# Two mixture-of-experts feed-forward layers around a multi-head attention layer

A Trainium2 kernel in raw Bass, and a series of changes to it. Each change is traced through the code, then its result is given.

The residual stream stays in SBUF as `x_res`, eight tiles of 128 tokens, while a feed-forward phase, an attention phase and a second feed-forward phase update it. In a feed-forward phase the tensor engine runs the shared layer and the routed experts as three-term products of high and low parts, and the scalar engine copies results out of the PSUM banks and applies the activations. The vector engine makes low parts, does the routing and adds `shared_out(j)` and `add(j)` into `x_res`; GpSimd scatters expert rows to `yd`, and they come back into `y_buf(j)`, which borrows `xn` and `rows`. Attention loops over eight pairs of heads, the tensor, scalar and vector engines each following a fixed list of items. Counting semaphores such as `s_add`, `s_dnv`, `s_y` and `s_bo` order everything, including one vector instruction after another.

## The inputs

The reference program's inputs, by name, type and shape:

~~~text
L0_attn_x: float32 [4, 256, 256]
L0_attn_W_Q: float32 [16, 256, 128]
L0_attn_W_K: float32 [16, 256, 128]
L0_attn_W_V: float32 [16, 256, 128]
L0_attn_W_O: float32 [16, 128, 256]
L0_attn_b_Q: float32 [16, 128]
L0_attn_b_K: float32 [16, 128]
L0_attn_b_V: float32 [16, 128]
L0_attn_b_O: float32 [256]
L0_ffn_gate_w: float32 [8, 256]
L0_ffn_w1: float32 [8, 352, 256]
L0_ffn_w2: float32 [8, 256, 176]
L0_ffn_shared_gate_up_w: float32 [1408, 256]
L0_ffn_shared_down_w: float32 [256, 704]
L0_ffn_shared_gate_w: float32 [1, 256]
~~~

## The kernel

This version passes the check below. Parts that the changes do not touch are left out, as marked.

~~~python
import numpy as np
import concourse.bass as bass
from concourse import mybir
from contextlib import ExitStack
FP32 = mybir.dt.float32
FP32R = mybir.dt.float32r
BF16 = mybir.dt.bfloat16
I32 = mybir.dt.int32
ALU = mybir.AluOpType
ACT = mybir.ActivationFunctionType
AX = mybir.AxisListType
P = 128
BATCH, SEQ, D = 4, 256, 256
TOK = BATCH * SEQ
NT = TOK // P
KD = D // P
HALF = 512
NE = 8
TOP_K = 2
IM = 176
IC = IM // 2
ISH = 704
SC = -(-ISH // P)
LASTW = ISH - (SC - 1) * P
assert 2 * LASTW == P
CH = 2 * KD * P
WGU = 2 * KD * ISH
STW = 3 * D
NG = NE + 1
NH, DH = 16, 128
NP = NH // 2
NM = TOP_K * NT + NE - 1
VOID = -(-NM // NT) * NT
AHEAD = 2
INV_AT = 4
ADDS = (0, 0, 0, 0, 1, 1)
OUT_LAG = 5
NST = 4
EPS = 1e-5
IGNORE = -100000.0
BIG = 3.0e38
INV_SCALE = 1.0 / float(np.sqrt(np.float32(DH)))
POOL_JOBS_FIRST = (1, 4, 5, 6, 7, 8, 9, 10, 11)
POOL_JOBS_SECOND = (1, 4)
POOL_LATE = (13, 15, 17, 19)
CUTS_FIRST = (3, 4, 6, 8, 10, 12, 19, 21)
CUTS_SECOND = (0, 1, 2, 4, 5, 6, 7, 8)
XN_OUT = (1, 3)
R1 = 8
C_ID = 0
C_DESC = C_ID + P
C_M128 = C_DESC + NE
C_LT = C_M128 + NT
C_MI = C_LT + NE * NE
C_MP = C_MI + NM
C_P = C_MP + NM
C_J = C_P + 1
C_VOID = C_J + TOP_K * NT
C_EPS = C_VOID + NM
C_NH = C_EPS + NT
C_ZERO = C_NH + NT
C_U = C_ZERO + 1
C_ONE = C_U + P
C_COL = C_ONE + P
C_MASK = C_COL + P
C_N = C_MASK + 3 * P
def constants():
# ... lines 68 to 83 left out
    c[:, C_J:C_J + TOP_K * NT] = VOID + np.arange(TOP_K * NT)
    c[:, C_VOID:C_VOID + NM] = P * np.arange(NM) + r[:, None]
    c[:, C_COL:C_COL + P] = r
    c[:, C_EPS:C_EPS + NT] = EPS
    c[:, C_NH:C_NH + NT] = -0.5
    return c
def macaron(nc, x_in, consts, wgate, wgu, wd, w1, w2, wqkv, wo, bqkv, bo, out):
    ctx = ExitStack()
    with ctx:
        def sbuf(name, shape, dt=FP32, stack=ctx):
            return stack.enter_context(nc.sbuf_tensor(name, shape, dt))
        def sem(name):
            return ctx.enter_context(nc.semaphore(name))
        xd = nc.dram_tensor("x_normed", (TOK, D), FP32, kind="Internal").ap()
        yd = nc.dram_tensor("y_by_token", (VOID * P + TOP_K * TOK, D), FP32, kind="Internal").ap()
# ... lines 99 to 115 left out
        bank = [ctx.enter_context(nc.psum_tensor(f"bank{b}", [P, HALF], FP32)) for b in range(8)]
        ident = cst[:, C_ID:C_ID + P]
        Y_BUF = (2, 3, 0, 1, 4, 5, 2, 3)
        s_y = [sem(f"s_y{b}") for b in range(6)]
        y_in = [0] * 6
        QKV = 3 * KD * 2 * DH
# ... lines 122 to 138 left out
        def split_matmuls(pe, psum, lhs, rhs, first, last):
            pe.matmul(psum, lhs[0], rhs[0], start=first, stop=False)
            pe.matmul(psum, lhs[0], rhs[1], start=False, stop=False)
            return pe.matmul(psum, lhs[1], rhs[0], start=False, stop=last)
        HT = NT // 2
        def norm_sems(tag):
            return {n: sem(f"{n}_{tag}") for n in ("stats", "mv", "rstd", "xn", "xt", "xth", "xtl")}
        def norm_stats(dve, s, half, loaded=None):
            for j in range(half * HT, (half + 1) * HT):
                if loaded is not None:
                    dve.wait_ge(loaded[j // 2], 16)
                dve.bn_stats(stats[:, j, :], x_res[:, j, :]).then_inc(s["stats"], 1)
            for j in range(half * HT, (half + 1) * HT):
                dve.wait_ge(s["stats"], j + 1)
                dve.bn_aggr(mv[:, j, :], stats[:, j, :]).then_inc(s["mv"], 1)
        def norm_rstd(pool, s, half):
            js = slice(half * HT, (half + 1) * HT)
            pool.wait_ge(s["mv"], (half + 1) * HT)
            pool.tensor_tensor(rstd[:, js], mv[:, js, 1], cst[:, C_EPS:C_EPS + HT], ALU.add).then_inc(s["rstd"], 1)
            pool.wait_ge(s["rstd"], 2 * half + 1)
            pool.tensor_tensor(rstd[:, js], rstd[:, js], cst[:, C_NH:C_NH + HT], ALU.pow).then_inc(s["rstd"], 1)
        def norm_apply(dve, s, half):
            dve.wait_ge(s["rstd"], 2 * half + 2)
            for j in range(half * HT, (half + 1) * HT):
                dve.tensor_scalar(xn[:, j, :], x_res[:, j, :], mv[:, j, 0:1], rstd[:, j:j + 1],
                                  ALU.subtract, ALU.mult).then_inc(s["xn"], 1)
        def norm_turn(pe, s, half, banks):
            pe.wait_ge(s["xn"], (half + 1) * HT)
            for k in range(KD):
                for j in range(HT):
# ... lines 169 to 171 left out
        def norm_high(act, s, half, banks):
            for k in range(KD):
                act.wait_ge(s["xt"], KD * half + k + 1)
                act.activation(xT_h[:, k, half * HALF:(half + 1) * HALF], bank[banks[k]][:, :],
                               ACT.Copy).then_inc(s["xth"], 1)
        def norm_low(dve, s, half, banks):
            cols = slice(half * HALF, (half + 1) * HALF)
            for k in range(KD):
                dve.wait_ge(s["xth"], KD * half + k + 1)
                dve.tensor_tensor(xT_l[:, k, cols], bank[banks[k]][:, :], xT_h[:, k, cols].bitcast(FP32),
                                  ALU.subtract).then_inc(s["xtl"], 1)
        def norm_wait(pe, s, half):
            pe.wait_ge(s["xth"], KD * (half + 1))
            pe.wait_ge(s["xtl"], KD * (half + 1))
        norm1, norm2, norm3 = norm_sems("norm1"), norm_sems("norm2"), norm_sems("norm3")
        def ffn(tag, first, n, after):
            loc = ExitStack()
            with loc:
                def sb(name, shape, dt=FP32):
                    return sbuf(f"{name}_{tag}", shape, dt, loc)
# ... lines 192 to 297 left out
                def lows(q, pool_side):
                    return sum((r in by_pool) == pool_side for r in range(q + 1))
                def wait_low(eng, q):
                    if lows(q, False):
                        eng.wait_ge(s_wl, lows(q, False))
                    if lows(q, True):
                        eng.wait_ge(s_wlp, lows(q, True))
                def flat(ap):
                    return ap.rearrange("p a b -> p (a b)") if len(ap.shape) == 3 else ap
                def job_high(act, q):
                    src, high, _ = jobs[q]
                    act.wait_ge(s_stage[q % NST], 16 * (q // NST + 1))
                    rows, cols = flat(high).shape
                    act.activation(flat(high), stage[q % NST][0:rows, 0:cols], ACT.Copy).then_inc(s_wh, 1)
# ... lines 312 to 317 left out
                def y_buf(j):
                    b = Y_BUF[j]
                    return xn[:, 2 * b:2 * b + 2, :] if b < 4 else rows[:, 2 * (b - 4):2 * (b - 4) + 2, :]
                def y_count(j):
                    return 16 * (y_in[Y_BUF[j]] + 1 + Y_BUF[:j].count(Y_BUF[j]))
# ... lines 323 to 325 left out
                def attention_high(act, t):
                    if t == 0:
                        act.wait_ge(s_wraw, 16)
                    cols = slice(t * (QKV // 3), (t + 1) * (QKV // 3))
                    act.activation(area_h[:, cols], w_raw[:, cols], ACT.Copy).then_inc(s_qh, 2)
# ... lines 331 to 340 left out
                def _(sp):
                    if first:
                        xv = x_in.rearrange("(j p) d -> p j d", p=P)
                        def load_x(j):
                            sp.dma_start(x_res[:, j:j + 2, :], xv[:, j:j + 2, :]).then_inc(s_x[j // 2], 16)
                        load_x(0)
                        sp.dma_start(cst[:, 0:C_U], consts[:, 0:C_U]).then_inc(s_cst, 16)
                        load_x(2)
                        sp.dma_start(wg_raw, wgate).then_inc(s_gate_in, 16)
                    for q, (src, high, _) in enumerate(jobs):
# ... lines 351 to 354 left out
                        if first and q == 0:
                            for j in range(HT, NT, 2):
                                load_x(j)
                            sp.dma_start(cst[:, C_U:C_N], consts[:, C_U:C_N]).then_inc(s_cst2, 16)
                        if q in XN_OUT:
                            j = XN_OUT.index(q) * HT
                            sp.wait_ge(n["xn"], j + HT)
                            sp.dma_start(xd.rearrange("(j p) d -> p j d", p=P)[:, j:j + HT, :],
                                         xn[:, j:j + HT, :]).then_inc(s_xd, 16)
                    if after:
                        wait_low(sp, len(jobs) - 1)
# ... lines 366 to 375 left out
                    if not first:
                        ov = out.rearrange("(j p) d -> p j d", p=P)
                        for j in range(NT):
                            sp.wait_ge(s_add, TOP_K * (j + 1))
                            sp.wait_ge(s_dnv, j + 1)
                            sp.dma_start(ov[:, j, :], x_res[:, j, :]).then_inc(s_out, 16)
                        sp.wait_ge(s_out, 16 * NT)
                @block.gpsimd
# ... lines 384 to 399 left out
                    def scatter(m):
                        pool.wait_ge(s_ye, m + 1)
                        pool.indirect_dma_start(
                            yd, bass.IndirectOffsetOnAxis(ap=place[:, m:m + 1], axis=0),
                            ye[m % 2], None).then_inc(s_yst[m % 2], 16)
# ... lines 405 to 423 left out
                    def logits_out(half):
                        act.wait_ge(s_lgt, half + 1)
                        for a in range(2):
                            act.activation(lgT[2 * half + a][0:NG, :], bank[6][0:NG, a * D:(a + 1) * D],
                                           ACT.Copy).then_inc(s_lgt_sb, 1)
# ... lines 429 to 437 left out
                    def width(c):
                        return P if c % SC < SC - 1 else LASTW
                    def shared_high(c):
                        act.wait_ge(s_hm, c + 1)
                        w = width(c)
                        act.activation(hT_h[0:w, c % SC, :], hs[c % 2][0:w, :], ACT.Copy).then_inc(s_hh, 1)
                    def gate_exps():
                        act.wait_ge(s_route, R1)
                        act.activation(gates[:, 0, :], best2[:, :], ACT.Exp).then_inc(s_exp, 1)
                        act.activation(gates[:, 1, :], lg[:, :, NE], ACT.Exp, scale=-1.0).then_inc(s_exp, 1)
# ... lines 448 to 472 left out
                    def tile_high(m, b):
                        act.wait_ge(s_tx, m + 1)
                        act.activation(xeT_h[b][:, :], bank[b][:, 0:KD * P], ACT.Copy).then_inc(s_txh, 1)
                    def inner_high(m, b):
                        act.wait_ge(s_th, m + 1)
                        act.activation(heT_h[b][:, :], bank[4 + b][0:IC, 0:2 * P], ACT.Copy).then_inc(s_thh, 1)
                    def inner_silu(m, b):
                        act.wait_ge(s_eu, m + 1)
                        act.activation(he[b][:, :], bank[2 + b][:, 0:IM], ACT.Silu).then_inc(s_es, 1)
                    def tile_out(m, q, b, guard=True):
                        act.wait_ge(s_ed, m + 1)
                        if guard:
                            act.wait_ge(s_yst[b], 16 * q)
                        act.activation(ye[b][:, :], bank[6 + b][:, 0:D], ACT.Copy).then_inc(s_ye, 1)
                    def step(m, q, b, guard=True):
                        tile_high(m + 1, 1 - b)
                        inner_silu(m, b)
                        inner_high(m - 1, 1 - b)
                        tile_out(m - 2, q - 1, b, guard)
# ... lines 492 to 518 left out
                def _(dve):
                    steps = [0]
                    def link(ins):
                        steps[0] += 1
                        ins.then_inc(s_route, 1)
                        dve.wait_ge(s_route, steps[0])
                    def wide(ap):
                        return ap.unsqueeze(2).to_broadcast([P, NT, NE])
                    desc = cst[:, C_DESC:C_DESC + NE].unsqueeze(1).to_broadcast([P, NT, NE])
                    def route():
# ... lines 529 to 541 left out
                        link(dve.tensor_tensor(sel[:, 1], sc[:, :, :], wide(lead[:, :]), ALU.is_equal))
                        dve.tensor_tensor(assigned[:, 0:NT, :], sel[:, 0], sel[:, 1], ALU.add).then_inc(s_assigned, 1)
                    def shared_mul(c):
                        dve.wait_ge(s_silu, c + 1)
                        if c % SC < SC - 1:
                            dve.tensor_tensor(hs[c % 2][:, :], hs[c % 2][:, :], bank[2 * (c % 2) + 1][:, :],
                                              ALU.mult).then_inc(s_hm, 1)
                        else:
                            dve.tensor_tensor(hs[c % 2][0:LASTW, :], hs[c % 2][0:LASTW, :],
                                              bank[2 * (c % 2)][0:LASTW, :], ALU.mult).then_inc(s_hm, 1)
                    def shared_low(c):
                        dve.wait_ge(s_hh, c + 1)
                        w = P if c % SC < SC - 1 else LASTW
                        dve.tensor_tensor(hT_l[0:w, c % SC, :], hs[c % 2][0:w, :],
                                          hT_h[0:w, c % SC, :].bitcast(FP32), ALU.subtract).then_inc(s_hl, 1)
                    def shared_out(j):
                        dve.wait_ge(s_dn, j + 1)
                        dve.scalar_tensor_tensor(x_res[:, j, :], bank[6 + j % 2][:, 0:D], gates_r[:, 1, j:j + 1],
                                                 x_res[:, j, :], ALU.mult, ALU.add).then_inc(s_dnv, 1)
                    def slots():
                        dve.wait_ge(s_rank, 1)
                        rank = bank[5][:, 0:(NT + 1) * NE].rearrange("p (a b) -> p a b", b=NE)
                        link(dve.tensor_tensor(cmp[:, :, :], wide(rank[:, NT, :]),
                                               cst[:, C_M128:C_M128 + NT].unsqueeze(1).to_broadcast([P, NE, NT]),
                                               ALU.is_gt))
                        link(dve.tensor_reduce(tiles_of[:, :], cmp[:, :, :], op=ALU.add, axis=AX.X))
                        link(dve.tensor_tensor(cmp[:, :, :], tiles_of[:, :].unsqueeze(1).to_broadcast([P, NE, NE]),
                                               cst[:, C_LT:C_LT + NE * NE].rearrange("p (a b) -> p a b", a=NE),
                                               ALU.mult))
                        link(dve.tensor_reduce(base[:, :], cmp[:, :, :], op=ALU.add, axis=AX.X))
                        link(dve.scalar_tensor_tensor(slot[:, :, :],
                                                      base[:, :].unsqueeze(1).to_broadcast([P, NT, NE]), float(P),
                                                      rank[:, 0:NT, :], ALU.mult, ALU.add))
                        link(dve.tensor_tensor(sel[:, :, :, :].rearrange("p t a b -> p t (a b)"),
                                               sel[:, :, :, :].rearrange("p t a b -> p t (a b)"),
                                               flat(slot[:, :, :]).unsqueeze(1).to_broadcast([P, TOP_K, NT * NE]),
                                               ALU.mult))
                        dve.tensor_reduce(slot_f[:, :], sel[:, :, :, :].rearrange("p t a b -> p (t a) b"),
                                          op=ALU.add, axis=AX.X).then_inc(s_route, 1)
                        steps[0] += 1
                        dve.wait_ge(s_route, steps[0])
# ... lines 583 to 587 left out
                        dve.wait_ge(s_slot, 2)
                        link(dve.tensor_tensor(tile_hot[:, :, :], slot_tile[:, :].unsqueeze(2).to_broadcast(copies),
                                               cst[:, C_MP:C_MP + NM].unsqueeze(1).to_broadcast(copies),
                                               ALU.is_equal))
                        dve.tensor_scalar(token_hot[:, :, 0, :], tile_hot[:, :, :], cst[:, C_P:C_P + 1], None,
                                          ALU.mult).then_inc(s_hot, 1)
                        dve.tensor_tensor(token_hot[:, :, 1, :], tile_hot[:, :, :],
                                          cst[:, C_J:C_J + TOP_K * NT].unsqueeze(2).to_broadcast(copies),
                                          ALU.mult).then_inc(s_hot, 1)
                    def rows_of_slots():
                        dve.wait_ge(s_slot, 3)
                        copies = [P, TOP_K * NT, P]
                        dve.tensor_tensor(row_hot, slot_row[:, :].unsqueeze(2).to_broadcast(copies),
                                          cst[:, C_COL:C_COL + P].unsqueeze(1).to_broadcast(copies),
                                          ALU.is_equal).then_inc(s_hot, 1)
                        dve.wait_ge(s_hot, 2)
                        link(dve.tensor_tensor(end[:, :], base[:, :], tiles_of[:, :], ALU.add))
                        link(dve.tensor_tensor(tile_cmp[0:1, :, :],
                                               cst[0:1, C_MI:C_MI + NM].unsqueeze(2).to_broadcast([1, NM, NE]),
                                               end[0:1, :].unsqueeze(1).to_broadcast([1, NM, NE]), ALU.is_ge))
                        link(dve.tensor_reduce(tile_f[0:1, :], tile_cmp[0:1, :, :], op=ALU.add, axis=AX.X))
                        dve.tensor_scalar(tile_e[0:1, :], tile_f[0:1, :], float(NE - 1), None,
                                          ALU.min).then_inc(s_expert, 1)
                    def tokens():
                        dve.wait_ge(s_inv, 1)
                        code = bank[5][:, NM:2 * NM]
                        link(dve.scalar_tensor_tensor(tok_f, code, 0.0, cst[:, C_VOID:C_VOID + NM],
                                                      ALU.is_equal, ALU.mult))
                        link(dve.tensor_tensor(tok_f, bank[5][:, 0:NM], tok_f, ALU.add))
                        link(dve.scalar_tensor_tensor(place[:, :], code, float(P), tok_f, ALU.mult, ALU.add))
                        dve.tensor_scalar(tok_i[:, :], place[:, :], TOK - 1, None,
                                          ALU.bitwise_and).then_inc(s_tok, 1)
                    def weights():
                        dve.wait_ge(s_exp, 2)
                        link(dve.tensor_scalar(gates_r[:, :, :], gates[:, :, :], 1.0, None, ALU.add))
                        link(dve.reciprocal(gates_r[:, :, :], gates_r[:, :, :]))
                        link(dve.tensor_scalar(gates_r[:, :, :], gates_r[:, :, :], 0.5, None, ALU.mult))
                        link(dve.tensor_tensor(cw2[:, :], gates[:, 0, :], gates_r[:, 0, :], ALU.mult))
                    def lows_of(qs):
                        for q in qs:
                            if q not in by_pool:
                                job_low(dve, q, s_wl)
                    if first:
                        norm_stats(dve, n, 0, s_x)
                        norm_apply(dve, n, 0)
                        norm_stats(dve, n, 1, s_x)
                        dve.wait_ge(s_gh, 1)
                        dve.tensor_tensor(flat(wg_l[:, :, :]), wg_raw, flat(wg_h[:, :, :]).bitcast(FP32),
                                          ALU.subtract).then_inc(s_gl, 1)
                        lows_of(before[0:1])
                        norm_low(dve, n, 0, (0, 1))
                        lows_of(before[1:])
                        dve.wait_ge(s_cst2, 16)
                        dve.tensor_copy(rank_w[:, :, :].rearrange("p a b -> p (a b)"),
                                        cst[:, C_U:C_ONE + P]).then_inc(s_rw, 1)
                    else:
                        norm_stats(dve, n, 1)
                    dve.memset(assigned[:, NT, :], 0.0).then_inc(s_rw, 1)
                    norm_apply(dve, n, 1)
                    lows_of(late_of[0])
                    shared_mul(0)
# ... lines 649 to 654 left out
                    for c in range(2, SC):
# ... lines 656 to 658 left out
                        if c == 3:
                            rows_of_slots()
                        if c == INV_AT:
                            tokens()
                        if c < SC - 1:
# ... lines 664 to 666 left out
                    for j in range(NT // 2):
                        some = -(-len(late_of[SC - 1]) // (NT // 2))
                        lows_of(late_of[SC - 1][some * j:some * (j + 1)])
                        shared_out(j)
                    for c in range(SC, SC + AHEAD):
                        shared_mul(c)
                        lows_of(late_of[c])
                        shared_low(c)
                    def tile_low(m, b):
                        dve.wait_ge(s_txh, m + 1)
                        dve.tensor_tensor(xeT_l[b][:, :], bank[b][:, 0:KD * P], xeT_h[b][:, :].bitcast(FP32),
                                          ALU.subtract).then_inc(s_txl, 1)
                    def inner_low(m, b):
                        dve.wait_ge(s_thh, m + 1)
                        dve.tensor_tensor(heT_l[b][:, :], bank[4 + b][0:IC, 0:2 * P], heT_h[b][:, :].bitcast(FP32),
                                          ALU.subtract).then_inc(s_thl, 1)
                    def inner_mul(m, b):
                        dve.wait_ge(s_es, m + 1)
                        dve.tensor_tensor(he[b][:, :], he[b][:, :], bank[2 + b][:, IM:2 * IM],
                                          ALU.mult).then_inc(s_em, 1)
                    tile_low(0, 0)
                    tile_low(1, 1)
# ... lines 689 to 697 left out
                    inner_mul(m, 1)
                    inner_low(m - 1, 0)
                    inner_mul(m + 1, 0)
                    inner_low(m, 1)
                    inner_low(m + 1, 0)
                    def add(j):
                        dve.wait_ge(s_y[Y_BUF[j]], y_count(j))
                        for t in range(TOP_K):
                            g = TOP_K * j + t
                            if g:
                                dve.wait_ge(s_add, g)
                            w = gates_r[:, 0, j:j + 1] if t == 0 else cw2[:, j:j + 1]
                            dve.scalar_tensor_tensor(x_res[:, j, :], y_buf(j)[:, t, :], w, x_res[:, j, :],
                                                     ALU.mult, ALU.add).then_inc(s_add, 1)
                    dve.wait_ge(s_dnv, NT // 2)
                    added = 0
                    for c in range(SC + AHEAD, 2 * SC):
                        shared_mul(c)
                        shared_low(c)
                        if after and c >= 2 * SC - 3:
                            attention_low(dve, c - (2 * SC - 3))
                        for _ in range(ADDS[c - SC]):
                            add(added)
                            added += 1
                    for j in range(added, NT // 2):
                        add(j)
                        if j == NT // 2 - 2:
                            shared_out(NT // 2)
                            shared_out(NT // 2 + 1)
                    if after:
                        dve.wait_ge(s_add, NT)
                        norm_stats(dve, after, 0)
                    for j in (NT - 2, NT - 1):
                        shared_out(j)
                    dve.wait_ge(s_dnv, NT)
                    for j in range(NT // 2, NT):
                        add(j)
                        if after and j == NT // 2:
                            norm_apply(dve, after, 0)
                    if after:
                        norm_low(dve, after, 0, (4, 5))
                @block.tensor
                def _(pe):
                    if first:
                        pe.wait_ge(s_cst, 16)
                        norm_turn(pe, n, 0, (0, 1))
                        norm_wait(pe, n, 0)
                        pe.wait_ge(s_gh, 1)
                        pe.wait_ge(s_gl, 1)
                    def logits(half):
                        if half:
                            pe.wait_ge(s_lgt_sb, 2)
                        toks = slice(half * HALF, (half + 1) * HALF)
                        for k in range(KD):
                            last = split_matmuls(pe, bank[6][:, :], (wg_h[:, k, :], wg_l[:, k, :]),
                                                 (xT_h[:, k, toks], xT_l[:, k, toks]), k == 0, k == KD - 1)
                        last.then_inc(s_lgt, 1)
                    def shared_up(c):
                        half, ch = divmod(c, SC)
                        if c >= 2:
                            pe.wait_ge(s_hm, c - 1)
                        if first and c < SC - 1:
                            pe.wait_ge(s_wh, c + 1)
                            wait_low(pe, c)
# ... lines 762 to 769 left out
                    def shared_down(half):
                        for j0 in (4 * half, 4 * half + 2):
                            for cs in (range(SC - 1), range(SC - 1, SC)):
                                for j in (j0, j0 + 1):
                                    if j % 4 >= 2 and cs[0] == 0:
                                        pe.wait_ge(s_dnv, j - 1)
                                    toks = slice((j % 4) * P, (j % 4 + 1) * P)
                                    for c in cs:
# ... lines 778 to 794 left out
                    for j in range(NT):
                        last = pe.transpose(bank[4][:, j * NG:(j + 1) * NG],
                                            lgT[j // 2][0:NG, (j % 2) * P:(j % 2 + 1) * P],
                                            cst[0:NG, C_ID:C_ID + NG])
                    last.then_inc(s_logits, 1)
                    shared_up(2)
# ... lines 801 to 829 left out
                    def expert(reg):
                        return pe.snap(reg, min_val=0, max_val=NE - 1)
                    def next_experts(m):
                        pe.reg_mov(e_down, e_turn)
                        pe.reg_mov(e_turn, e_up)
                        pe.reg_load(e_up, tile_e[0:1, bass.ds(m, 1)])
# ... lines 836 to 876 left out
                    pe.wait_ge(s_expert, 1)
                    pe.wait_ge(s_dnv, NT // 2)
                    for reg in (e_up, e_turn):
                        pe.reg_load(reg, tile_e[0:1, 0:1])
# ... lines 881 to 911 left out
        def attention():
            loc = ExitStack()
            with loc:
                def sb(name, shape, dt=FP32):
                    return sbuf(f"{name}_a", shape, dt, loc)
# ... lines 917 to 922 left out
                NS = 5
# ... lines 924 to 949 left out
                U = 2 * BATCH
                PROJ = 12
                ORDER = ("A0 A1 O3 A2 A3 V0 S0 V1 S1 B0 S2 B1 S3 T0 B2 M0 T1 B3 M1 T2 V2 S4 M2 S5 "
                         "T3 V3 M3 S6 T4 S7 M4 T5 O0 M5 T6 O1 M6 T7 O2 M7").split()
                ACT_ORDER = ("A0 A2 V0 E0 E1 B0 E2 T0 E3 B2 Z0 T1 Z1 T2 V2 Z2 E4 T3 E5 Z3 T4 E6 Z4 T5 E7 Z5 "
                             "T6 Z6 T7 Z7").split()
                DVE_ORDER = ("A1 O3 A3 K0 V1 K1 R0 K2 B1 R1 K3 R2 L0 R3 B3 L1 K4 L2 K5 R4 V3 L3 K6 R5 K7 L4 R6 "
                             "O0 L5 R7 O1 L6 L7 O2").split()
                BANKED = [item for item in ORDER if item[0] in "ABVO"]
                BANK = {item: at % 2 for at, item in enumerate(BANKED)}
                ON_ACT = [item for item in ACT_ORDER if item[0] in "ABV"]
                ON_DVE = [item for item in DVE_ORDER if item[0] in "ABV"]
                PROJECTED = [item for item in ORDER if item[0] in "ABV"]
                ZB = (2, 7)
                def unit(u):
                    return u // 2, u % 2
# ... lines 966 to 968 left out
                def _(sp):
                    sp.dma_start(bo_sb[:, :], bo.partition_broadcast(P)).then_inc(s_bo, 16)
                    with sp.Fori(1, NP) as i:
                        sp.wait_ge(s_ql, i)
# ... lines 973 to 975 left out
                PIECE = QKV // 6
                zero = cst[:, C_ZERO:C_ZERO + 1]
                @block.gpsimd
                def _(pool):
                    def w_flat(t):
                        return t[:, :, :, :].rearrange("p a b c -> p (a b c)")
                    def o_flat(t):
                        return t[:, :, :].rearrange("p a b -> p (a b)")
                    def split_qkv(i, c):
# ... lines 985 to 989 left out
                        pool.tensor_tensor(w_flat(w_h)[:, cols], w_raw[:, cols], zero.to_broadcast([P, PIECE]),
                                           ALU.add).then_inc(s_qh, 1)
                        pool.wait_ge(s_qh, 6 * i + c + 1)
                        ins = pool.tensor_tensor(w_flat(w_l)[:, cols], w_raw[:, cols],
# ... lines 994 to 997 left out
                    def body(i, more):
# ... lines 999 to 1001 left out
                        pool.tensor_tensor(o_flat(wo_h), wo_raw, zero.to_broadcast([P, 2 * D]),
                                           ALU.add).then_inc(s_woh, 1)
                        pool.wait_ge(s_woh, i + 1)
                        pool.tensor_tensor(o_flat(wo_l), wo_raw, o_flat(wo_h).bitcast(FP32),
                                           ALU.subtract).then_inc(s_wol, 1)
                        for u in range(U):
                            pool.wait_ge(s_rr, U * i + u + 1)
                            b = u % NS
                            pool.tensor_tensor(s[b][:, 0:P], s[b][:, 0:P],
                                               rr[:, b, 0:1].to_broadcast([P, P]), ALU.mult).then_inc(s_p, 1)
                            pool.tensor_tensor(s[b][:, P:3 * P], s[b][:, P:3 * P],
                                               rr[:, b, 1:2].to_broadcast([P, 2 * P]), ALU.mult).then_inc(s_p, 1)
                            if more != "last" and u >= 2:
                                split_qkv(i + 1, u - 2)
                    body(0, "first")
# ... lines 1017 to 1028 left out
                    def proj(i, item):
                        act.wait_ge(s_proj, PROJ * i + PROJECTED.index(item) + 1)
                        src = bank[BANK[item]][:, :]
                        x = int(item[1])
                        if item[0] == "V":
                            act.activation(proj_out(item), src, ACT.Copy).then_inc(s_pa, 1)
                        else:
                            act.activation(proj_out(item), src, ACT.Identity,
                                           bias=bias[:, x // 2, x % 2:x % 2 + 1]).then_inc(s_pa, 1)
# ... lines 1038 to 1043 left out
                    def turned(i, u):
                        act.wait_ge(s_pt, U * i + u + 1)
                        act.activation(pT[u % 2][:, :], bank[5 + u % 2][:, 0:3 * P], ACT.Copy).then_inc(s_ptv, 1)
                    def z_high(i, u):
                        bt, h = unit(u)
                        act.wait_ge(s_z, U * i + u + 1)
                        act.activation(zT_h[:, h, bt * SEQ:(bt + 1) * SEQ], bank[ZB[u % 2]][:, 0:SEQ], ACT.Identity,
                                       bias=bias[:, 2, h:h + 1]).then_inc(s_zh, 1)
                    def body(i, order):
                        act.wait_ge(s_bp, i + 1)
                        for item in order:
                            kind, x = item[0], int(item[1])
                            if kind in "ABV":
                                proj(i, item)
                            else:
                                {"E": exps, "T": turned, "Z": z_high}[kind](i, x)
                    norm_high(act, n, 1, (5, 6))
                    body(0, ACT_ORDER)
                    with act.Fori(1, NP) as i:
                        body(i, ACT_ORDER)
                    norm_high(act, norm3, 0, (3, 4))
                @block.vector
                def _(dve):
                    norm_stats(dve, n, 1)
                    dve.wait_ge(s_b, 16)
                    dve.tensor_copy(bias[:, :, :], bias_all[:, :, 0:2]).then_inc(s_bp, 1)
                    norm_apply(dve, n, 1)
                    norm_low(dve, n, 1, (5, 6))
                    dve.wait_ge(s_bo, 16)
                    dve.wait_ge(n["xn"], NT)
                    for j in range(NT):
                        last = dve.tensor_tensor(x_res[:, j, :], x_res[:, j, :], bo_sb[:, :], ALU.add)
                    last.then_inc(s_bo, 1)
                    dve.wait_ge(s_bo, 17)
                    def proj(i, item):
                        dve.wait_ge(s_proj, PROJ * i + PROJECTED.index(item) + 1)
                        src = bank[BANK[item]][:, :]
                        x = int(item[1])
                        if item[0] == "V":
                            dve.tensor_copy(proj_out(item), src).then_inc(s_pv, 1)
                        else:
                            dve.tensor_scalar(proj_out(item), src, bias[:, x // 2, x % 2:x % 2 + 1], None,
                                              ALU.add).then_inc(s_pv, 1)
                    def masked(i, u):
                        b = u % NS
                        at = U * i + u
                        dve.wait_ge(s_sc, at + 1)
                        dve.scalar_tensor_tensor(s[b][:, :], bank[3 + u % 2][:, 0:3 * P], -INV_SCALE,
                                                 cst[:, C_MASK:C_MASK + 3 * P], ALU.mult, ALU.max).then_inc(s_sm, 1)
                        dve.wait_ge(s_sm, at + 1)
                        for t, cols in ((0, slice(0, P)), (1, slice(P, 3 * P))):
                            dve.tensor_reduce(mn[:, b, t:t + 1], s[b][:, cols], op=ALU.min,
                                              axis=AX.X).then_inc(s_mn, 1)
                    def recip(i, u):
                        b = u % NS
                        dve.wait_ge(s_e, 2 * (U * i + u + 1))
                        dve.reciprocal(rr[:, b, :], rs[:, b, :]).then_inc(s_rr, 1)
                    def z_low(i, u):
                        bt, h = unit(u)
                        cols = slice(bt * SEQ, (bt + 1) * SEQ)
                        dve.wait_ge(s_zh, U * i + u + 1)
                        dve.scalar_tensor_tensor(zT_l[:, h, cols], bank[ZB[u % 2]][:, 0:SEQ],
                                                 bias[:, 2, h:h + 1], zT_h[:, h, cols].bitcast(FP32),
                                                 ALU.add, ALU.subtract).then_inc(s_zl, 1)
                    def added(i, bt):
                        dve.wait_ge(s_o, BATCH * i + bt + 1)
                        r = x_res[:, 2 * bt:2 * bt + 2, :].rearrange("p a b -> p (a b)")
                        dve.tensor_tensor(r, r, bank[BANK[f"O{bt}"]][:, :], ALU.add).then_inc(s_ov, 1)
                    def body(i, fresh=False):
                        dve.wait_ge(s_bp, i + 1)
                        for item in DVE_ORDER:
                            kind, x = item[0], int(item[1])
                            if kind in "ABV":
                                proj(i, item)
                            elif item == "O3":
                                if not fresh:
                                    added(i - 1, x)
                            else:
                                if item == "O2":
                                    dve.wait_ge(s_zl, U * (i + 1))
                                {"K": masked, "R": recip, "L": z_low, "O": added}[kind](i, x)
                    def next_bias(i):
                        dve.tensor_copy(bias[:, :, :], bias_all[:, :, bass.ds(2 * i + 2, 2)]).then_inc(s_bp, 1)
                    body(0, True)
                    next_bias(0)
                    with dve.Fori(1, NP - 1) as i:
                        body(i)
                        next_bias(i)
                    body(NP - 1)
                    norm_stats(dve, norm3, 0)
                    added(NP - 1, BATCH - 1)
                    norm_apply(dve, norm3, 0)
                    norm_low(dve, norm3, 0, (3, 4))
                @block.tensor
                def _(pe):
                    def bank_free(i, item, fresh):
                        at = BANKED.index(item)
                        if fresh and at < 2:
                            return
                        if fresh and BANKED[at - 2] == "O3":
                            at -= 2
                        prior = BANKED[at - 2]
# ... lines 1146 to 1152 left out
                    def projected(i, *items):
                        pe.wait_ge(s_pa, (PROJ // 2) * i + max(ON_ACT.index(x) + 1 for x in items if x in ON_ACT))
                        pe.wait_ge(s_pv, (PROJ // 2) * i + max(ON_DVE.index(x) + 1 for x in items if x in ON_DVE))
                    def proj(i, item, fresh):
                        kind, x = item[0], int(item[1])
                        b = bank[BANK[item]]
                        bank_free(i, item, fresh)
                        if kind == "V":
                            for j in range(2):
                                toks = slice((2 * x + j) * P, (2 * x + j + 1) * P)
                                for k in range(KD):
                                    last = split_matmuls(pe, b[:, j * 2 * DH:(j + 1) * 2 * DH],
                                                         (xT_h[:, k, toks], xT_l[:, k, toks]),
                                                         (w_h[:, 2, k, :], w_l[:, 2, k, :]), k == 0, k == KD - 1)
                        else:
                            t, h, half = x // 2, x % 2, "AB".index(kind)
                            toks = slice(half * HALF, (half + 1) * HALF)
                            w = slice(h * DH, (h + 1) * DH)
                            for k in range(KD):
                                last = split_matmuls(pe, b[:, :], (w_h[:, t, k, w], w_l[:, t, k, w]),
                                                     (xT_h[:, k, toks], xT_l[:, k, toks]), k == 0, k == KD - 1)
                        last.then_inc(s_proj, 1)
# ... lines 1175 to 1196 left out
                    def mix(i, u):
# ... lines 1198 to 1209 left out
                        pe.matmul(bank[ZB[u % 2]][:, P:2 * P], v[:, 2 * bt + 1, e], pT[u % 2][:, 2 * P:3 * P],
                                  start=False, stop=True).then_inc(s_z, 1)
                    def project(i, bt, fresh=False, end=False):
                        pe.wait_ge(s_zh, U * i + 2 * bt + 2)
                        pe.wait_ge(s_zl, U * i + 2 * bt + 2)
# ... lines 1215 to 1227 left out
                        last.then_inc(s_o, 1)
                    def body(i, fresh):
                        pe.wait_ge(s_ql, i + 1)
                        for item in ORDER:
# ... lines 1232 to 1252 left out
def kernel(**inputs):
    import concourse.bacc as bacc
    from concourse.bass_utils import run_bass_kernel_spmd
    def chunks(w, rows, p):
        w = w.reshape(*w.shape[:-2], rows // p, p, w.shape[-1])
        return np.moveaxis(w, -2, 0)
# ... lines 1259 to 1266 left out
    def heads(w):
        w = w.reshape(NP, 2, KD, P, DH)
        return w.transpose(0, 3, 2, 1, 4)
# ... lines 1270 to 1284 left out
    for name, arr in arrays.items():
        arr = np.ascontiguousarray(arr)
        ins[f"in_{name}"] = arr
        aps[name] = nc.dram_tensor(f"in_{name}", arr.shape, mybir.dt.from_np(arr.dtype), kind="ExternalInput").ap()
    aps["out"] = nc.dram_tensor("out_0", (TOK, D), FP32, kind="ExternalOutput").ap()
# ... lines 1290 to 1293 left out
~~~

## The check

Each version is built for the chip and then run in the instruction-level simulator with its race detector on. The run must end, and the outputs must be finite and agree with the reference within bounds. A version can fail by a data race (a PSUM bank conflict among them), a semaphore race, a deadlock, NaN or inf, wrong values, a read of memory that it has not written, or a refusal by the build. The simulator fills memory that was never written with NaN and refuses most reads of bytes that still belong to an earlier tile.

## Change 1, to the kernel above

~~~diff
--- before.py
+++ after.py
@@ -33,7 +33,7 @@
 VOID = -(-NM // NT) * NT
 AHEAD = 2
 INV_AT = 4
-ADDS = (0, 0, 0, 0, 1, 1)
+ADDS = (0, 0, 0, 0, 1, 0)
 OUT_LAG = 5
 NST = 4
 EPS = 1e-5
@@ -719,21 +719,23 @@
                         for _ in range(ADDS[c - SC]):
                             add(added)
                             added += 1
+                    for j in (NT // 2, NT // 2 + 1):
+                        shared_out(j)
                     for j in range(added, NT // 2):
                         add(j)
-                        if j == NT // 2 - 2:
-                            shared_out(NT // 2)
-                            shared_out(NT // 2 + 1)
                     if after:
                         dve.wait_ge(s_add, NT)
                         norm_stats(dve, after, 0)
+                    dve.wait_ge(s_dnv, NT // 2 + 2)
+                    for j in (NT // 2, NT // 2 + 1):
+                        add(j)
+                    if after:
+                        norm_apply(dve, after, 0)
                     for j in (NT - 2, NT - 1):
                         shared_out(j)
                     dve.wait_ge(s_dnv, NT)
-                    for j in range(NT // 2, NT):
+                    for j in (NT - 2, NT - 1):
                         add(j)
-                        if after and j == NT // 2:
-                            norm_apply(dve, after, 0)
                     if after:
                         norm_low(dve, after, 0, (4, 5))
                 @block.tensor
@@ -1069,12 +1071,6 @@
                     dve.tensor_copy(bias[:, :, :], bias_all[:, :, 0:2]).then_inc(s_bp, 1)
                     norm_apply(dve, n, 1)
                     norm_low(dve, n, 1, (5, 6))
-                    dve.wait_ge(s_bo, 16)
-                    dve.wait_ge(n["xn"], NT)
-                    for j in range(NT):
-                        last = dve.tensor_tensor(x_res[:, j, :], x_res[:, j, :], bo_sb[:, :], ALU.add)
-                    last.then_inc(s_bo, 1)
-                    dve.wait_ge(s_bo, 17)
                     def proj(i, item):
                         dve.wait_ge(s_proj, PROJ * i + PROJECTED.index(item) + 1)
                         src = bank[BANK[item]][:, :]
@@ -1113,6 +1109,13 @@
                         dve.wait_ge(s_bp, i + 1)
                         for item in DVE_ORDER:
                             kind, x = item[0], int(item[1])
+                            if fresh and item == "K0":
+                                dve.wait_ge(s_bo, 16)
+                                dve.tensor_tensor(x_res[:, :, :], x_res[:, :, :],
+                                                  bo_sb[:, :].unsqueeze(1).to_broadcast([P, NT, D]),
+                                                  ALU.add).then_inc(s_bo, 1)
+                            if fresh and item == "O0":
+                                dve.wait_ge(s_bo, 17)
                             if kind in "ABV":
                                 proj(i, item)
                             elif item == "O3":
~~~

ADDS drops one early add, shared_out for the third-quarter tiles, their add calls and norm_apply(dve, after, 0) move earlier, and the bo_sb add becomes one instruction at K0. Two things are to be checked: whether norm_apply writes xn only after every y_buf read of those bytes, and whether the x_res bias add is ordered after norm_apply(dve, n, 1)'s reads and before added's first update.

`norm_apply(dve, after, 0)` writes `xn[:, 0:4, :]`. By `Y_BUF = (2, 3, 0, 1, 4, 5, 2, 3)` and `y_buf`, those bytes are buffers 0 and 1, each listed once, for j = 2 and j = 3. Tiles 4 and 5 read `rows`, and tiles 6 and 7 read `xn[:, 4:8, :]`. Each `add` raises `s_add` twice, so `dve.wait_ge(s_add, NT)` at 8 passes only when `add(0)` to `add(3)` have finished. The write stands behind that wait, and the adds that follow it touch other bytes.

`norm_apply(dve, n, 1)` reads `x_res[:, 4:8, :]`. `norm_low(dve, n, 1, (5, 6))` comes next and waits for `xth` at 3 and 4. `norm_high` raises those after `xt`, on transposes issued behind `pe.wait_ge(s["xn"], (half + 1) * HT)`, which is 8 and counts all four reads. They are therefore over before item K0.

The bias add takes `s_bo` from 16 to 17. O3 is skipped when `fresh`, so the first `added` is O0, behind `dve.wait_ge(s_bo, 17)`. Both orders hold.

Verdict: it passes the check.

Result: the version passed the check.

## Change 2, on top of change 1

~~~diff
--- before.py
+++ after.py
@@ -734,8 +734,10 @@
                     for j in (NT - 2, NT - 1):
                         shared_out(j)
                     dve.wait_ge(s_dnv, NT)
-                    for j in (NT - 2, NT - 1):
+                    for j in range(NT // 2, NT):
                         add(j)
+                        if after and j == NT // 2:
+                            norm_apply(dve, after, 0)
                     if after:
                         norm_low(dve, after, 0, (4, 5))
                 @block.tensor
~~~

The last add loop now runs over range(NT // 2, NT) and calls norm_apply(dve, after, 0) after j == NT // 2, with the preceding lines kept. Two things are to be checked: whether each x_res[:, j, :] receives each of its TOP_K rows exactly once, and whether the increments of s_add and after["xn"] match the counts their waiters use.

The version it starts from already runs `add(j)` for `(NT // 2, NT // 2 + 1)`, tiles 4 and 5, after `dve.wait_ge(s_dnv, NT // 2 + 2)`, and those lines stay. The new loop covers j = 4 to 7. Tiles 4 and 5 of `x_res` thus receive four row additions each in place of `TOP_K`, two.

`s_add` is 8 when the first `add(4)` begins. Its wait for g = 9 is real there, and `add(5)` carries the count to 12, having itself waited for 11. In the second `add(4)` the waits are again 8 and 9, both long met. Its t = 1 instruction reads `x_res[:, 4, :]`, which t = 0 has just written, and nothing holds it back. The Trainium skill's page "VectorE: DVE Perf Modes" says the drain does not make such a same-engine read safe, so this is a data race.

The repeated `norm_apply` also lifts `after["xn"]` from 4 to 8, the count `norm_turn` wants for half 1. It follows the second `add(4)`, and doubled sums show only in the final comparison, so the race is met first.

Verdict: it fails with a data race.

Result: the version failed with a data race.

~~~text
RaceCondition: Single-core race (core 0)
READ(x_res) without proper synchronization with prior op WRITE(x_res) which is DVE instruction #209, but this READ is only synchronized with DVE instructions through #208.
Prior Instruction I-903 : DVE TensorScalarPtr wait:S[s_add_f0]>=8 out=[dt.float32@x_res_set+1024:[[2048, 128], [1, 256]]] in=[dt.float32@rows_f0_set:[[1024, 128], [1, 256]], dt.float32@gates_r_f0_set+4:[[16, 128], [1, 1]], dt.float32@x_res_set+1024:[[2048, 128], [1, 256]]] op0=AluOpType.mult reverse0=False op1=AluOpType.add reverse1=False apply_transpose=False is_tensor_scalar_addr=False is_scalar_tensor_tensor=True is_tensor_tensor_scan=False negate_second_output=False  update:S[s_add_f0]++1
[cut]
~~~

## Change 3, on top of change 1

~~~diff
--- before.py
+++ after.py
@@ -33,7 +33,7 @@
 VOID = -(-NM // NT) * NT
 AHEAD = 2
 INV_AT = 4
-ADDS = (0, 0, 0, 0, 1, 0)
+ADDS = (0, 0, 0, 0, 1, 1)
 OUT_LAG = 5
 NST = 4
 EPS = 1e-5
@@ -719,10 +719,11 @@
                         for _ in range(ADDS[c - SC]):
                             add(added)
                             added += 1
-                    for j in (NT // 2, NT // 2 + 1):
-                        shared_out(j)
                     for j in range(added, NT // 2):
                         add(j)
+                        if j == NT // 2 - 2:
+                            shared_out(NT // 2)
+                            shared_out(NT // 2 + 1)
                     if after:
                         dve.wait_ge(s_add, NT)
                         norm_stats(dve, after, 0)
~~~

ADDS regains its last early add, and shared_out(NT // 2) and shared_out(NT // 2 + 1) move back inside the add loop, after j == NT // 2 - 2. Two things are to be checked: whether that loop, starting at added, reaches j == NT // 2 - 2 before the wait for s_dnv at NT // 2 + 2, and whether add(1)'s s_y wait at c == 11 can be met there.

The loop over `range(SC + AHEAD, 2 * SC)` is c = 8 to 11 and uses `ADDS[2]` to `ADDS[5]`, so `add(0)` at c == 10 and `add(1)` at c == 11 leave `added` at 2. The next loop is `range(2, 4)`, and `NT // 2 - 2` is 2, its first j. It issues `add(2)`, `shared_out(4)`, `shared_out(5)`, `add(3)`. `s_dnv` goes from 4 to 6 there, ahead of the wait for 6.

`add(1)` waits for `s_y[3]` at `16 * (y_in[3] + 1)`, the first load of `xn[:, 6:8, :]`. `scatter` fills `yd` behind `s_ye`, and the vector engine's expert steps, down to `inner_low(m + 1, 0)`, all stand before `def add`. Only `shared_out(4)` and `shared_out(5)` move behind `add(1)`. They write `x_res[:, 4:6, :]`, which no expert step reads.

From `shared_low(11)` through `norm_stats` the vector stream is now the printed kernel's, line for line. It meets the unchanged remainder with `s_add` at 8 and `s_dnv` able to reach 6, the same counts as in the version it starts from.

Verdict: it passes the check.

Result: the version passed the check.
